# A change to a kernel

A Trainium2 kernel in raw Bass. Each change is traced through the code before it is run; then its result is given, and at the end why.

## The inputs

From the reference program:

~~~python
kernel_name = 'mk_prb_d2_jaxref_r8_c5fa6e'
~~~

The reference program's inputs, by name, type and shape:

~~~text
L0_attn_inputs: float32 [4, 1024, 128]
L0_attn_Wqkv_w: float32 [3072, 128]
L0_attn_Wqkv_b: float32 [3072]
L0_attn_Wo_w: float32 [128, 1024]
L0_attn_Wo_b: float32 [128]
L0_attn_ghost: float32 [16]
L0_ffn_w_gate: float32 [352, 128]
L0_ffn_w_up: float32 [352, 128]
L0_ffn_w_down: float32 [128, 352]
L1_attn_Wq: float32 [8, 128, 128]
L1_attn_bq: float32 [8, 128]
L1_attn_Wk: float32 [8, 128, 128]
L1_attn_bk: float32 [8, 128]
L1_attn_Wv: float32 [8, 128, 128]
L1_attn_bv: float32 [8, 128]
L1_attn_Wo: float32 [8, 128, 128]
L1_attn_bo: float32 [8, 128]
L1_attn_ln1_s: float32 [8, 128]
L1_attn_ln1_b: float32 [8, 128]
L1_attn_W1: float32 [8, 128, 512]
L1_attn_b1: float32 [8, 512]
L1_attn_W2: float32 [8, 512, 128]
L1_attn_b2: float32 [8, 128]
L1_attn_ln2_s: float32 [8, 128]
L1_attn_ln2_b: float32 [8, 128]
L1_ffn_router_w: float32 [128, 8]
L1_ffn_router_b: float32 [8]
L1_ffn_w1: float32 [8, 128, 512]
L1_ffn_b1: float32 [8, 512]
L1_ffn_w2: float32 [8, 512, 128]
L1_ffn_b2: float32 [8, 128]
~~~

## The kernel

This version passes the check below. Parts that the changes do not touch are left out, as marked.

~~~python
from contextlib import ExitStack
import concourse.bass as bass
from concourse import mybir
ALU = mybir.AluOpType
ACT = mybir.ActivationFunctionType
AX = mybir.AxisListType
F32 = mybir.dt.float32
F32R = mybir.dt.float32r
BF16 = mybir.dt.bfloat16
U32 = mybir.dt.uint32
P = 128
BATCH, SEQ, D = 4, 1024, 128
TILES = BATCH * SEQ // P
TB = SEQ // P
CH = 512
CHUNKS = BATCH * SEQ // CH
TC = CH // P
HEADS, DH = 16, 64
PAIRS = HEADS // 2
# ... lines 20 to 22 left out
LAYERS, FF, FC = 8, 512, 4
EXPERTS = 8
EPS_OUTER, EPS_LN, EPS_ATTN = 1e-5, 1e-6, 1e-6
MASKED = -1e30
UNITS_MOE = (2 * BATCH * SEQ) // CH + EXPERTS - 1
ROW = D + 4
GATE0, FIRST, X0, SECOND, GATE1 = 0, 1, 2, ROW - 2, ROW - 1
INTEGER = 1.5 * 2 ** 23
class Count:
    def __init__(self, ctx, nc, name, per_turn=0, credit=0):
        self.sem = ctx.enter_context(nc.semaphore(name))
        self.per_turn, self.credit = per_turn, credit
    def at(self, turn, n):
        return turn * self.per_turn + (n + self.credit)
def sbuf(ctx, nc, name, shape, dt=F32):
    return ctx.enter_context(nc.sbuf_tensor(name, shape, dt))
def psum(ctx, nc, name, shape, dt=F32):
    return ctx.enter_context(nc.psum_tensor(name, shape, dt))
class Chain:
    def __init__(self, eng, count, turn=0):
        self.eng, self.count, self.turn, self.n = eng, count, turn, 0
    def link(self, ins):
        self.n += 1
        ins.then_inc(self.count.sem, 1)
        self.eng.wait_ge(self.count.sem, self.count.at(self.turn, self.n))
# ... lines 48 to 51 left out
def fp4_round_trip(dve, chain, src, dst, bmax, scale, rinv, t0, t1, nb):
# ... lines 53 to 56 left out
    link = chain.link
    link(dve.tensor_reduce(bmax, blocks(src), AX.X, ALU.max, apply_absolute_value=True))
    link(dve.tensor_scalar(scale, bmax, 1.0 / 6.0, 1e-12, ALU.mult, ALU.max))
    link(dve.reciprocal(rinv, scale))
    link(dve.tensor_scalar(rinv, rinv, BELOW, None, ALU.mult))
    link(dve.tensor_tensor(blocks(t0), blocks(src), spread(rinv), ALU.mult))
    link(dve.tensor_scalar(t1.bitcast(U32), t0.bitcast(U32), EXPONENT_BITS, None, ALU.bitwise_and))
    link(dve.tensor_scalar(t1, t1, 1.0, ROUNDER, ALU.max, ALU.mult))
    link(dve.tensor_tensor(t0, t0, t1, ALU.add))
    link(dve.tensor_tensor(t0, t0, t1, ALU.subtract))
    link(dve.tensor_tensor(blocks(dst), blocks(t0), spread(scale), ALU.mult))
FP4_LINKS = 10
def make_constants(pool, k):
    pool.memset(k.ident[:], 0.0).then_inc(k.made.sem, 1)
    pool.memset(k.eps_outer[:], EPS_OUTER).then_inc(k.made.sem, 1)
# ... lines 72 to 76 left out
def make_sink(pool, k):
    pool.memset(k.sink[:], 0.0).then_inc(k.made.sem, 1)
    pool.iota(k.sink_id[:], pattern=[[CH, UNITS_MOE], [P, TC]], base=2 * BATCH * SEQ, channel_multiplier=1)        .then_inc(k.made.sem, 1)
    pool.wait_ge(k.made.sem, CONSTANTS + 3)
    for col in (FIRST, SECOND):
# ... lines 82 to 87 stand in the diff
    with ExitStack() as ctx:
        w_raw = sbuf(ctx, nc, "w_raw", [P, 3 * HEADS * DH])
        raw.w_rows = w_rows = sbuf(ctx, nc, "w_rows", [P, 6, D])
        raw.wd_rows = wd_rows = sbuf(ctx, nc, "wd_rows", [P, INNER])
        raw.bias_b = bias_b = sbuf(ctx, nc, "bias_b", [P, D])
# ... lines 93 to 99 stand in the diff
        w_max = sbuf(ctx, nc, "w_block_max", [P, 6 * D // QB])
        w_scale = sbuf(ctx, nc, "w_scale", [P, 6 * D // QB])
        w_rinv = sbuf(ctx, nc, "w_scale_inverse", [P, 6 * D // QB])
        bank = [psum(ctx, nc, f"n1_bank{i}", [P, CH]) for i in range(8)]
        GATE, DOWN = 4, 6
        def count(name):
            return Count(ctx, nc, f"n1_{name}")
        stat, aggregated, shift_links, shifted = (count(n) for n in (
            "stat", "aggregated", "shift_links", "shifted"))
        wlinks, wturned, wkept = count("weight_links"), count("weight_turned"), count("weight_kept")
        normed, turned, hi_kept, lo_kept = (count(n) for n in ("x_normed", "x_turned", "x_hi_kept", "x_lo_kept"))
        biased, w_split, const_made = count("biased"), count("qkv_weights_split"), count("attn_constants_made")
        def hold(eng, cnt, n):
            if n > 0:
                eng.wait_ge(cnt.sem, n)
        def chunk(c):
            return slice(c * CH, (c + 1) * CH)
# ... lines 117 to 121 left out
        def _(pool):
            def invert_root(b):
                at = slice(b * TB, (b + 1) * TB)
                pool.wait_ge(aggregated.sem, b + 1)
# ... lines 126 to 136 stand in the diff
            for b in range(1, BATCH):
                invert_root(b)
            make_sink(pool, k)
            pool.wait_ge(raw.loaded, 96)
            for c in range(CHUNKS):
                pool.wait_ge(normed.sem, c + 1)
                out = k.resid[:, c * TC:(c + 1) * TC, :]
                pool.tensor_tensor(out, out, bias_b[:].unsqueeze(1).broadcast_to([P, TC, D]), ALU.add)\
                    .then_inc(biased.sem, 1)
        @block.tensor
        def _(pe):
# ... lines 148 to 153 left out
            for c in range(CHUNKS):
                if c == 2:
                    turn_weights()
                pe.wait_ge(normed.sem, c + 1)
                hold(pe, lo_kept, c - 3)
                for t in range(TC):
                    ins = pe.transpose(bank[c % 4][:, t * P:(t + 1) * P], xn[:, c % 4, t, :], k.ident[:])
                ins.then_inc(turned.sem, 1)
# ... lines 162 to 166 left out
        def _(act):
            def normalise(c):
                act.wait_ge(shifted.sem, c // 2 + 1)
                hold(act, turned, c - 3)
                for t in range(TC):
                    n = c * TC + t
                    ins = act.activation(xn[:, c % 4, t, :], k.resid[:, n, :], ACT.Identity,
                                         bias=raw.shift[:, n:n + 1], scale=k.rstd[:, n:n + 1])
                ins.then_inc(normed.sem, 1)
            def keep_hi(c):
                act.wait_ge(turned.sem, c + 1)
                act.activation(k.x_hi[:, chunk(c)], bank[c % 4][:], ACT.Copy).then_inc(hi_kept.sem, 1)
# ... lines 179 to 185 left out
            act.activation(raw.w_hi[:], w_raw[:], ACT.Copy).then_inc(w_split.sem, 1)
# ... lines 187 to 195 left out
        def _(dve):
            def statistics(b):
                dve.wait_ge(raw.x_loaded[b], 16)
                for t in range(b * TB, (b + 1) * TB):
                    dve.bn_stats(stats[:, t, :], k.resid[:, t, :]).then_inc(stat.sem, 1)
                dve.wait_ge(stat.sem, (b + 1) * TB)
                for t in range(b * TB, (b + 1) * TB):
                    ins = dve.bn_aggr(k.mv[:, t, :], stats[:, t, :])
                ins.then_inc(aggregated.sem, 1)
# ... lines 205 to 208 left out
            def low_half(c):
                dve.wait_ge(hi_kept.sem, c + 1)
                dve.tensor_tensor(k.x_lo[:, chunk(c)], bank[c % 4][:], k.x_hi[:, chunk(c)].bitcast(F32),
                                  ALU.subtract).then_inc(lo_kept.sem, 1)
# ... lines 213 to 228 left out
TURNS = BATCH * PAIRS
# ... lines 230 to 232 left out
def attention_constants(pool, nc, raw, made):
# ... lines 234 to 248 left out
    for j in range(2):
        for part, at in ((slice(0, P), 64 * j - 64), (slice(0, DH), 64 * j)):
# ... lines 251 to 261 left out
class Slots:
    def __init__(self, ctx, nc):
        self.free = [Count(ctx, nc, f"work_free{s}") for s in range(2)]
        self.place, self.filled = {}, [0, 0]
        turn = 0
        for t in range(-1, TURNS + 1):
# ... lines 268 to 274 left out
        slot, before = self.place[fill]
        if before:
            pe.wait_ge(self.free[slot].sem, before)
    def wait_done(self, pe, *fill):
        slot, before = self.place[fill]
        pe.wait_ge(self.free[slot].sem, before + 1)
    def release(self, ins, *fill):
        ins.then_inc(self.free[self.place[fill][0]].sem, 1)
def lives(t):
# ... lines 284 to 289 stand in the diff
        [("rows", t, 10)] * lives(t) + [("rows", t, 11)] * lives(t)
        + [("qk", n, 0), ("qk", n, 1)] * lives(n),
        [("rows", n, 0), ("rows", n, 1)] * lives(n) + [("neg", t, 1)] * lives(t) + [("den", t - 1, 1)] * lives(t - 1),
        [("rows", n, 2), ("rows", n, 3)] * lives(n) + [("ffn_x", n)] * lives(n)
        + [("out", t - 1, 1)] * second(t - 1),
        [("rows", n, 4), ("rows", n, 5)] * lives(n) + [("den", t, 0)] * lives(t)
        + [("ffn_up", n)] * lives(n) + [("v", n, 0)] * (lives(n) and n % 2 == 0),
        [("rows", n, 6), ("rows", n, 7)] * lives(n) + [("neg", n, 0)] * lives(n)
        + [("ffn_h", t)] * lives(t) + [("v", n, 1)] * (lives(n) and n % 2 == 0),
        [("rows", n, 8), ("rows", n, 9)] * lives(n) + [("ffn_down", t)] * lives(t) + [("out", t, 0)] * second(t),
    ]
    return [fill for step in steps for fill in step]
def attention(nc, k, raw, x):
    with ExitStack() as ctx:
# ... lines 304 to 308 left out
        v_sb = sbuf(ctx, nc, "v_sb", [P, 2, TB, 2 * P])
# ... lines 310 to 320 left out
        slots = Slots(ctx, nc)
        fin = sbuf(ctx, nc, "ffn_x_raw", [P, 2, D])
        fx = sbuf(ctx, nc, "ffn_x", [P, D])
# ... lines 324 to 332 left out
        def count(name, per):
            return Count(ctx, nc, name, per)
# ... lines 335 to 339 left out
        turned = count("neg_turned", 2)
# ... lines 341 to 364 left out
        def hold(eng, cnt, n):
            if n > 0:
                eng.wait_ge(cnt.sem, n)
# ... lines 368 to 381 left out
        def _(sp):
# ... lines 383 to 388 left out
            sp.dma_start(k.sorted_rows.rearrange("(u p t) c -> p u (t c)", t=TC, p=P),
                         flat(k.sink).unsqueeze(1).broadcast_to([P, UNITS_MOE, TC * ROW]))              .then_inc(k.rows_cleared, 16)
# ... lines 391 to 393 left out
        def _(pe):
            def project(n, halved):
# ... lines 396 to 398 left out
                for which in range(2):
# ... lines 400 to 403 left out
                    pe.matmul(to, w_lo[:, w], k.x_hi[:, x], start=False, stop=True).then_inc(projected.sem, 1)
            def rows(n, r):
# ... lines 406 to 408 left out
                slots.wait_free(pe, "rows", n, r)
# ... lines 410 to 463 left out
            def turn_neg(t, g):
                slots.wait_free(pe, "neg", t, g)
                pe.wait_ge(steps.sem, steps.at(t, 2 + 3 * g))
                pe.transpose(work[:, slots.at("neg", t, g), 0, 0:P], raw.neg_cols[:, g, :].bitcast(F32), k.ident[:])\
                  .then_inc(turned.sem, 1)
# ... lines 469 to 561 left out
        def _(act):
            def keep_high(n, halved):
                p, par = n // 8 * 2 + n % 2, n % 2
                for which, to in enumerate((q_hi, k_hi)):
                    act.wait_ge(projected.sem, projected.at(n, 2 * halved + which + 1))
                    act.activation(to[:, par, halved * CH:(halved + 1) * CH],
                                   work[:, slots.at("qk", n, halved), which, :], ACT.Identity,
                                   bias=bqk[:, which * PAIRS + p:which * PAIRS + p + 1]).then_inc(hi_out.sem, 1)
# ... lines 570 to 580 left out
            def copy_av(t, g):
# ... lines 582 to 584 left out
                act.activation(av_raw[:, g, :], av[:], ACT.Copy).then_inc(av_out.sem, 1)
            def invert(t, g):
# ... lines 587 to 590 left out
                slots.release(act.activation(rden[:], work[:, slots.at("den", t, g), 0, :], ACT.Ln,
                                             bias=ghost[:, p:p + 1]), "den", t, g)
                slots.wait_done(act, "den", t, g)
                act.activation(rden[:], rden[:], ACT.Exp, scale=-1.0).then_inc(inverted.sem, 1)
            def ffn_normalise(m):
# ... lines 596 to 598 left out
                act.activation(fx[:], fin[:, m % 2, :], ACT.Identity, bias=raw.shift[:, m:m + 1],
                               scale=k.rstd[:, m:m + 1]).then_inc(x_normed.sem, 1)
# ... lines 601 to 609 left out
            def ffn_sigmoid(m):
                act.wait_ge(clamped.sem, m + 1)
                act.activation(sig[:], sig[:], ACT.Exp, scale=-1.0).then_inc(sig_made.sem, 1)
                act.wait_ge(sig_made.sem, sig_made.at(m, 1))
                act.activation(sig[:], sig[:], ACT.Ln, bias=raw.ones[:, 0:1]).then_inc(sig_made.sem, 1)
                act.wait_ge(sig_made.sem, sig_made.at(m, 2))
                act.activation(sig[:], sig[:], ACT.Exp, scale=-1.0).then_inc(sig_made.sem, 1)
# ... lines 617 to 659 left out
        def _(dve):
# ... lines 661 to 668 left out
            def split_neg(n, g):
                chain = Chain(dve, steps, n)
                chain.n = 2 * g
                cols = raw.neg_cols[:, g, :].rearrange("p (h a) -> p h a", h=2)
                slots.wait_done(dve, "rows", n, 3 if g == 0 else 11)
                if g:
                    slots.wait_done(dve, "rows", n, 10)
# ... lines 676 to 679 left out
            def spread_neg(t, g):
                dve.wait_ge(turned.sem, turned.at(t, g + 1))
# ... lines 682 to 714 left out
            def block_scales(chain, src, top, scale, rinv, ready):
# ... lines 716 to 719 left out
                dve.tensor_scalar(rinv[:], rinv[:], BELOW, None, ALU.mult).then_inc(chain.count.sem, 1)
# ... lines 721 to 727 left out
            def ffn_binades_x(m):
                dve.wait_ge(x_pool.sem, x_pool.at(m, 1))
                hold(dve, x_turned, m)
                binades(Chain(dve, x_binade, m), fx_t[0][:], fx_t[1][:]).then_inc(x_binade.sem, 1)
# ... lines 732 to 739 left out
            def ffn_binades_h(m):
                dve.wait_ge(h_div.sem, m + 1)
                hold(dve, h_turned, m)
                binades(Chain(dve, h_links, m), fh_t[0][:], fh_t[1][:]).then_inc(h_links.sem, 1)
            def ffn_round_h(m):
                chain = Chain(dve, h_links, m)
# ... lines 746 to 756 left out
            for t in range(-1, TURNS + 1):
# ... lines 758 to 772 left out
                for step in range(2, 6):
# ... lines 774 to 780 left out
                    if step == 2 and lives(t - 1):
# ... lines 782 to 793 left out
                        ffn_binades_h(t)
                    if step == 3 and now:
                        ffn_round_h(t)
                    if step == 4 and then:
# ... lines 798 to 803 stand in the diff
                g, j, c0 = unit(u)
                n = t * UNITS + u
                pool.wait_ge(exped.sem, 2 * n + 2)
                if diagonal(u):
# ... lines 808 to 824 left out
            def ffn_divide_x(m):
                pool.wait_ge(x_scaled.sem, x_scaled.at(m, 4))
                hold(pool, x_pool, x_pool.at(m, 0))
                pool.tensor_tensor(blocks(fx_t[0][:]), blocks(fx[:]), spread(fx_rinv[:]), ALU.mult)\
                    .then_inc(x_pool.sem, 1)
            def ffn_round_x(m):
# ... lines 831 to 835 left out
                pool.tensor_tensor(blocks(fx_t[1][:]), blocks(fx_t[0][:]), spread(fx_scale[:]), ALU.mult)\
                    .then_inc(x_pool.sem, 1)
            def ffn_gate(m):
                pool.wait_ge(clamped.sem, m + 1)
                pool.tensor_tensor(gu[:, 0, :], gu[:, 0, :], gu[:, 1, :], ALU.mult).then_inc(h_made.sem, 1)
            def ffn_h(m):
                pool.wait_ge(sig_made.sem, sig_made.at(m, 3))
                pool.wait_ge(h_made.sem, h_made.at(m, 1))
                pool.tensor_tensor(fh, gu[:, 0, :], sig[:], ALU.mult).then_inc(h_made.sem, 1)
            def ffn_divide_h(m):
                pool.wait_ge(h_scaled.sem, h_scaled.at(m, 4))
                hold(pool, hq_done, m)
                pool.tensor_tensor(blocks(fh_t[0][:]), blocks(fh), spread(fh_rinv[:]), ALU.mult)\
                    .then_inc(h_div.sem, 1)
            def ffn_scale_back_h(m):
                pool.wait_ge(h_links.sem, h_links.at(m, 4))
                pool.tensor_tensor(blocks(fh_t[1][:]), blocks(fh_t[0][:]), spread(fh_scale[:]), ALU.mult)\
                    .then_inc(hq_done.sem, 1)
            ffn_divide_x(0)
            for t in range(-1, TURNS):
                for u in range(UNITS):
                    if lives(t):
                        total(t, u)
                    if u == 0 and lives(t):
                        ffn_h(t)
                    if u == 1 and lives(t + 1):
                        ffn_round_x(t + 1)
                    if u == 4 and lives(t):
                        ffn_divide_h(t)
                    if u == 7 and lives(t):
                        ffn_scale_back_h(t)
                    if u == 9 and lives(t + 1):
# ... lines 868 to 879 stand in the diff
        logits = sbuf(ctx, nc, "logits", [P, TILES, EXPERTS])
        best = sbuf(ctx, nc, "best", [P, TILES, 8])
        which = sbuf(ctx, nc, "which", [P, TILES, 8], U32)
        whichf = sbuf(ctx, nc, "which_f", [P, TILES, 2])
        number = sbuf(ctx, nc, "expert_number", [P, EXPERTS])
        unit_at = sbuf(ctx, nc, "unit_number", [P, UNITS_MOE])
        token = sbuf(ctx, nc, "token_number", [P, TILES], U32)
        earlier = sbuf(ctx, nc, "earlier_rows", [P, P], BF16)
        ones = sbuf(ctx, nc, "count_ones", [P, P], BF16)
        gap = sbuf(ctx, nc, "gap", [P, TILES])
        second = sbuf(ctx, nc, "second", [P, TILES])
        hit = [sbuf(ctx, nc, f"hit{i}", [P, TILES, EXPERTS]) for i in range(2)]
        both = sbuf(ctx, nc, "hit_both", [P, TILES + 1, EXPERTS], BF16)
        ntile = sbuf(ctx, nc, "expert_units", [P, EXPERTS])
        run = [sbuf(ctx, nc, f"unit_run{i}", [P, 4 + EXPERTS]) for i in range(2)]
        first = sbuf(ctx, nc, "first_unit", [P, EXPERTS])
        place = sbuf(ctx, nc, "place", [P, TILES, EXPERTS])
        slot = sbuf(ctx, nc, "slot_f", [P, 2, TILES])
        ended = sbuf(ctx, nc, "units_ended", [P, UNITS_MOE, EXPERTS])
        owner = sbuf(ctx, nc, "unit_owner", [P, UNITS_MOE])
        bank = [psum(ctx, nc, f"route_bank{i}", [P, CH]) for i in range(8)]
        XT, LT, LB, RANK = 0, 2, 4, 6
# ... lines 902 to 915 stand in the diff
        def chunk(c):
            return slice(c * CH, (c + 1) * CH)
        block = ctx.enter_context(nc.Block())
        @block.sync
        def _(sp):
            sp.dma_start(rw[:], router_w).then_inc(loaded.sem, 16)
            sp.dma_start(rbias[:], router_b.rearrange("(e a) -> e a", a=1)).then_inc(loaded.sem, 16)
# ... lines 923 to 951 stand in the diff
            pool.memset(both[:, TILES, :], 0.0).then_inc(made.sem, 1)
            for i in range(2):
                pool.memset(run[i][:], 0.0).then_inc(made.sem, 1)
            pool.iota(token[:], pattern=[[P, TILES]], base=0, channel_multiplier=1).then_inc(made.sem, 1)
            pool.wait_ge(made.sem, MADE + 5)
            pool.tensor_copy(k.rows[:, :, FIRST], token[:]).then_inc(made.sem, 1)
            pool.wait_ge(made.sem, MADE + 6)
# ... lines 959 to 972 stand in the diff
                ins.then_inc(turned.sem, 1)
            def turn_logits(c):
                pe.wait_ge(log_out.sem, c + 1)
                hold(pe, log_kept, c - 1)
                for t in range(TC):
                    ins = pe.transpose(bank[LB + c % 2][:, t * EXPERTS:(t + 1) * EXPERTS],
                                       logT[:, c % 2, t * P:(t + 1) * P], k.ident[0:EXPERTS, 0:EXPERTS])
                ins.then_inc(log_turned.sem, 1)
            pe.wait_ge(loaded.sem, 32)
            turn_x(0)
# ... lines 983 to 989 stand in the diff
                if c:
                    turn_logits(c - 1)
            turn_logits(CHUNKS - 1)
            rank = bank[RANK][:, 0:(TILES + 1) * EXPERTS].rearrange("p (t e) -> p t e", e=EXPERTS)
            pe.wait_ge(made.sem, MADE + 5)
            pe.wait_ge(links.sem, 4)
            pe.matmul(rank, earlier[:], both[:], start=True, stop=False)
            for t in range(TILES):
                rest = TILES - t
                ins = pe.matmul(rank[:, t + 1:, :], ones[:],
                                both[:, t:t + 1, :].broadcast_to([P, rest, EXPERTS]),
                                start=False, stop=(t == TILES - 1))
            ins.then_inc(ranked.sem, 1)
# ... lines 1003 to 1018 stand in the diff
                act.activation(logT[:, c % 2, :], bank[LT + c % 2][0:EXPERTS, :], ACT.Identity, bias=rbias[:])\
                   .then_inc(log_out.sem, 1)
            act.preload_act_table_set("natural_log_exp_and_others")
            act.wait_ge(loaded.sem, 32)
            for c in range(CHUNKS):
                normalise(c)
                if c:
                    keep(c - 1)
                if c > 1:
                    bias(c - 2)
            keep(CHUNKS - 1)
            bias(CHUNKS - 2)
            bias(CHUNKS - 1)
            act.wait_ge(links.sem, 5)
# ... lines 1033 to 1045 stand in the diff
                   .then_inc(log_kept.sem, 1)
                dve.wait_ge(log_kept.sem, c + 1)
                for t in range(c * TC, (c + 1) * TC):
                    dve.max(best[:, t, :], logits[:, t, :]).then_inc(found.sem, 1)
                dve.wait_ge(found.sem, (c + 1) * TC)
# ... lines 1051 to 1059 stand in the diff
            shape = [P, TILES, EXPERTS]
            dve.wait_ge(indexed.sem, CHUNKS)
            dve.wait_ge(made.sem, MADE + 7)
            link(dve.tensor_copy(whichf[:], which[:, :, 0:2]))
# ... lines 1064 to 1066 left out
            link(dve.tensor_tensor(both[:, 0:TILES, :], hit[0][:], hit[1][:], ALU.add))
# ... lines 1068 to 1070 left out
            link(dve.reciprocal(k.rows[:, :, GATE0], gap[:]))
            link(dve.tensor_tensor(k.rows[:, :, GATE1], second[:], k.rows[:, :, GATE0], ALU.mult))
            rank = bank[RANK][:, 0:(TILES + 1) * EXPERTS].rearrange("p (t e) -> p t e", e=EXPERTS)
            dve.wait_ge(ranked.sem, 1)
            link(dve.tensor_scalar(ntile[:], rank[:, TILES, :], 1.0 / CH, (CH - 1) / CH - 0.5 + 0.25 / CH,
                                   ALU.mult, ALU.add))
# ... lines 1077 to 1082 left out
            link(dve.scalar_tensor_tensor(out=place[:], in0=first[:].unsqueeze(1).broadcast_to(shape),
                                          scalar=float(CH), in1=rank[:, 0:TILES, :], op0=ALU.mult, op1=ALU.add))
            for i in range(2):
                link(dve.tensor_tensor(hit[i][:], hit[i][:], place[:], ALU.mult))
                link(dve.tensor_reduce(slot[:, i, :], hit[i][:], AX.X, ALU.add))
            for i in range(2):
                link(dve.tensor_scalar(k.slot_at[:, i, :], slot[:, i, :], float(ROW), float(X0 * i), ALU.mult, ALU.add))
            wide = [P, UNITS_MOE, EXPERTS]
# ... lines 1091 to 1112 left out
        sem = self.loaded[u].sem
# ... lines 1114 to 1122 left out
def linear_layers(nc, k, weights, prefetch, then):
    with ExitStack() as ctx:
# ... lines 1125 to 1128 left out
        power = sbuf(ctx, nc, "l_power", [P, TC])
# ... lines 1130 to 1151 left out
        stats = [sbuf(ctx, nc, f"l_stats{s}", [P, 2, TC, 6]) for s in range(2)]
        mv = [sbuf(ctx, nc, f"l_mv{s}", [P, 2, TC, 2]) for s in range(2)]
        var = [sbuf(ctx, nc, f"l_var{s}", [P, 2, TC]) for s in range(2)]
        rstd = [sbuf(ctx, nc, f"l_rstd{s}", [P, 2, TC]) for s in range(2)]
        bank = [psum(ctx, nc, f"l_bank{i}", [P, CH]) for i in range(8)]
        N = 2 * CHUNKS
        TURNS = LAYERS // 2
        DEPTH = CHUNKS
        def count(name, per=N):
            return Count(ctx, nc, f"l_{name}", per)
# ... lines 1162 to 1171 left out
        add = [count(f"added{s}") for s in range(2)]
# ... lines 1173 to 1226 left out
        def _(pool):
            pool.memset(eps_attn[:], EPS_ATTN).then_inc(consts.sem, 1)
            pool.memset(power[:], -0.5).then_inc(consts.sem, 1)
# ... lines 1230 to 1245 left out
            def inverse_root(o, s, m):
                if o.runs(m):
# ... lines 1248 to 1254 left out
                    pool.tensor_tensor(rstd[s][:, r, :], var[s][:, r, :], power[:], ALU.pow).then_inc(rs[s].sem, 1)
            def slot(o):
                inverse_root(o, 0, o.n - 2)
                m = o.n - 5
                if o.runs(m):
                    o.wait(out[1], m)
                    pool.sem_inc(k.passed, 1)
                    pool.tensor_copy(k.x_hi[:, cols(m)], k.state[:, cols(m)]).then_inc(s_h.sem, 1)
# ... lines 1263 to 1279 left out
                if o.runs(m):
# ... lines 1281 to 1283 left out
                    pool.tensor_scalar(q[:, m % CHUNKS, :], yk[:, m % 2, :], less[:, b:b + 1], ratio[:, b:b + 1],
                                       ALU.mult, ALU.add).then_inc(v_d.sem, 1)
# ... lines 1286 to 1371 left out
        def _(act):
            def slot(o):
# ... lines 1374 to 1391 left out
                if o.runs(m):
# ... lines 1393 to 1397 left out
                    act.activation(yk[:, m % 2, :], q[:, m % CHUNKS, :], ACT.Ln, bias=eps_attn[:],
                                   scale=tot[:, 0, b:b + 1]).then_inc(ln_a.sem, 1)
                exp(K, ek)
                if o.runs(m):
                    o.wait(ln_a, m)
                    act.activation(yk[:, m % 2, :], yk[:, m % 2, :], ACT.Exp, scale=-1.0).then_inc(y_a.sem, 1)
# ... lines 1404 to 1411 left out
                if o.runs(m):
                    o.wait(t_b[1], m)
                    act.activation(k.state[:, cols(m)], bank[SHORT][:], ACT.Identity,
                                   bias=one(m, B2N), scale=one(m, S2)).then_inc(out[1].sem, 1)
# ... lines 1416 to 1426 left out
                if o.runs(m):
# ... lines 1428 to 1430 left out
                    act.activation(x1[:, m % 2, :], bank[SHORT][:], ACT.Identity,
                                   bias=one(m, B1N), scale=one(m, S1)).then_inc(out[0].sem, 1)
# ... lines 1433 to 1436 left out
        def _(dve):
            def statistics(o, s, b_, m):
                if o.runs(m):
                    r = m % 2
                    o.wait(t_a[s], m)
                    for t in range(TC):
                        dve.bn_stats(stats[s][:, r, t, :], b_[:, t * P:(t + 1) * P]).then_inc(st[s].sem, 1)
                    o.wait(st[s], m, TC, TC)
                    dve.sem_inc(k.passed, 1)
                    for t in range(TC):
                        ins = dve.bn_aggr(mv[s][:, r, t, :], stats[s][:, r, t, :])
                    ins.then_inc(ag[s].sem, 1)
            def normalise(o, s, b_, m):
                if o.runs(m):
                    r = m % 2
                    o.wait(rs[s], m)
                    o.wait(t_b[s], m - 2)
                    for t in range(TC):
                        at = slice(t * P, t * P + P)
                        ins = dve.tensor_scalar(xhat[s][:, r, at], b_[:, at], mv[s][:, r, t, 0:1],
                                                rstd[s][:, r, t:t + 1], ALU.subtract, ALU.mult)
                    ins.then_inc(nm[s].sem, 1)
            def slot(o):
# ... lines 1460 to 1481 left out
                if o.runs(m) and m % 2:
# ... lines 1483 to 1486 left out
                    chain = Chain(dve, tiny, o.turn)
# ... lines 1488 to 1525 left out
class ExpertWeights:
    RING = 3
    COLUMN_RING = 6
# ... lines 1529 to 1533 left out
        self.rows = [sbuf(ctx, nc, f"e_rows{r}", [P, TC, ROW]) for r in range(self.RING)]
# ... lines 1535 to 1553 left out
def scatter_rows(pool, k, n):
    t, i = n // 2, n % 2
    part = slice(X0 * i, X0 * i + X0 + D)
    pool.indirect_dma_start(k.sorted_rows.rearrange("s (c a) -> (s c) a", a=1),
                            bass.IndirectOffsetOnAxis(ap=k.slot_at[:, i, t:t + 1], axis=0),
                            k.rows[:, t, part], None).then_inc(k.scattered, 16)
SCATTERS = 2 * TILES
def experts(nc, k, weights, out):
    CB1, CB2 = 0, FC
    N = UNITS_MOE
    with ExitStack() as ctx:
# ... lines 1565 to 1581 left out
        bank = [psum(ctx, nc, f"e_bank{i}", [P, CH]) for i in range(8)]
        XT, UP, DOWN, OUT = 0, 1, 5, 6
        BASE = (7, 1, 2, 3, 4)
        def count(name):
            return Count(ctx, nc, f"e_{name}")
# ... lines 1587 to 1589 left out
        x_turned, x_hi, x_lo, noted = (count(n) for n in ("x_turned", "x_high", "x_low", "rows_noted"))
# ... lines 1591 to 1595 left out
        def hold(eng, cnt, n):
            if n > 0:
                eng.wait_ge(cnt.sem, n)
# ... lines 1599 to 1617 left out
        def _(sp):
# ... lines 1619 to 1631 left out
            for c in range(CHUNKS):
                sp.wait_ge(based.sem, CHUNKS + 2 * (c + 1))
                sp.dma_start(out[c * CH:(c + 1) * CH, :].rearrange("(t p) d -> p t d", p=P),
                             k.resid[:, c * TC:(c + 1) * TC, :]).then_inc(stored.sem, 16)
# ... lines 1636 to 1646 left out
        def _(pe):
# ... lines 1648 to 1654 left out
            def up(u, parts):
                r = u % 2
                pe.wait_ge(w_low.sem, w1_by(u))
                pe.wait_ge(x_hi.sem, u + 1)
# ... lines 1659 to 1701 left out
        def _(act):
            def gelus(u, parts):
                r = u % 2
                weights.wait(act, u)
                for f in parts:
                    act.wait_ge(f1.sem, u * FC + f + 1)
                    hold(act, halved, 2 * ((u - 2) * FC + f + 1))
                    act.activation(h[:, r, f, :], bank[UP + f][:], ACT.Gelu,
                                   bias=col[u % weights.COLUMN_RING][:, CB1 + f:CB1 + f + 1]).then_inc(hg.sem, 1)
            def scale_rows(u):
# ... lines 1712 to 1714 left out
                for t in range(TC):
                    ins = act.activation(ys[:, u % 2, t, :], bank[OUT][:, t * P:(t + 1) * P], ACT.Identity,
                                         scale=gate[:, u, t:t + 1])
                ins.then_inc(scaled.sem, 1)
            def high_half(u):
                act.wait_ge(x_turned.sem, u + 1)
                hold(act, f1, (u - 1) * FC)
                act.activation(xs_hi[:, u % 2, :], bank[XT][:], ACT.Copy).then_inc(x_hi.sem, 1)
            def split_w1(u):
                weights.wait(act, u)
                hold(act, f1, (u - 1) * FC)
                act.activation(w1_hi[u % 2][:], w1_raw[u % 3][:], ACT.Copy).then_inc(w_high.sem, 1)
            def split_w2(u):
                weights.wait(act, u)
                hold(act, f2, u - 1)
                act.activation(w2_hi[u % 2][:], w2_raw[u % 3][:], ACT.Copy).then_inc(w_high.sem, 1)
            def bias(u):
# ... lines 1732 to 1752 left out
        def _(dve):
            def halves(u, parts):
                r = u % 2
                hold(dve, f2, u - 1)
                for f in parts:
                    dve.wait_ge(hg.sem, u * FC + f + 1)
                    dve.tensor_copy(h_hi[:, r, f, :], h[:, r, f, :]).then_inc(halved.sem, 1)
                    dve.wait_ge(halved.sem, 2 * (u * FC + f) + 1)
                    dve.tensor_tensor(h_lo[:, r, f, :], h[:, r, f, :], h_hi[:, r, f, :].bitcast(F32),
                                      ALU.subtract).then_inc(halved.sem, 1)
            def low_half(u):
                dve.wait_ge(x_hi.sem, u + 1)
                dve.tensor_tensor(xs_lo[:, u % 2, :], bank[XT][:], xs_hi[:, u % 2, :].bitcast(F32), ALU.subtract)\
                   .then_inc(x_lo.sem, 1)
# ... lines 1767 to 1785 left out
            for s in SLOTS:
                if here(s + 2):
                    split_w1(s + 2)
                if here(s + 1):
                    halves(s + 1, (0, 1))
                if here(s + 2):
                    low_half(s + 2)
                if here(s + 1):
                    halves(s + 1, (2, 3))
# ... lines 1795 to 1798 left out
            for c in range(CHUNKS):
                dve.wait_ge(x_turned.sem, N + c + 1)
                r = flat(k.resid[:, c * TC:(c + 1) * TC, :])
                dve.tensor_tensor(r, r, bank[BASE[c % 5]][:], ALU.add).then_inc(based.sem, 1)
            for c in range(CHUNKS):
                r = flat(k.resid[:, c * TC:(c + 1) * TC, :])
                both = slice(c * CH, (c + 1) * CH)
# ... lines 1806 to 1812 left out
def program(nc, x, wqkv, bqk, bv, wo, wo_bias, ghost, w_gate, w_up, w_down,
            l_wqkv, l_wo, l_w1, l_w2, l_columns, router_w, router_b, e_w1, e_w2, e_columns, out):
    with ExitStack() as ctx:
        k = Kept()
        k.passed = ctx.enter_context(nc.semaphore("waits_passed"))
        k.made = Count(ctx, nc, "constants_made")
        k.ident = sbuf(ctx, nc, "ident", [P, P])
        k.identb = sbuf(ctx, nc, "identb", [P, P], BF16)
        k.eps_outer = sbuf(ctx, nc, "eps_outer", [P, 1])
# ... lines 1822 to 1827 stand in the diff
        k.sink_id = sbuf(ctx, nc, "sink_id", [P, UNITS_MOE, TC], U32)
        k.sink_row = sbuf(ctx, nc, "sink_row", [P, UNITS_MOE, TC])
        k.rows_cleared = ctx.enter_context(nc.semaphore("rows_cleared"))
        k.scattered = ctx.enter_context(nc.semaphore("rows_scattered"))
        k.sorted_rows = nc.dram_tensor("sorted_rows", [UNITS_MOE * CH, ROW], F32, kind="Internal").ap()
        k.parts = nc.dram_tensor("parts", [2 * BATCH * SEQ + UNITS_MOE * CH, D], F32, kind="Internal").ap()
# ... lines 1834 to 1838 left out
        k.state = sbuf(ctx, nc, "state", [P, BATCH * SEQ])
        k.rows = sbuf(ctx, nc, "rows", [P, TILES, ROW])
        k.slot_at = sbuf(ctx, nc, "slot_at", [P, 2, TILES], U32)
        k.unit_expert = sbuf(ctx, nc, "unit_expert", [P, UNITS_MOE], U32)
# ... lines 1843 to 1857 left out
def first_buffers(ctx, nc):
    raw = Kept()
    raw.shift = sbuf(ctx, nc, "n1_shift", [P, TILES])
# ... lines 1861 to 1876 left out
    raw.x_loaded = [ctx.enter_context(nc.semaphore(f"x_loaded{b}")) for b in range(BATCH)]
# ... lines 1878 to 1928 left out
~~~

## The check

Each version is built for the chip and then run in the instruction-level simulator with its race detector on. The run must end, and the outputs must be finite and agree with the reference within bounds. A version can fail by a data race, a semaphore race, a deadlock, NaN or inf, wrong values, a read of memory that it has not written, or a refusal by the build. The simulator fills memory that was never written with NaN and refuses most reads of bytes that still belong to an earlier tile.

## Change 1, to the kernel above

~~~diff
--- before.py
+++ after.py
@@ -82,6 +82,22 @@
         pool.tensor_copy(k.sink[:, :, col], k.sink_id[:, UNITS_MOE - 1, :]).then_inc(k.made.sem, 1)
     pool.tensor_copy(k.sink_row[:], k.sink_id[:]).then_inc(k.made.sem, 1)
 CONSTANTS = 5
+def statistics_of_batch(dve, k, b):
+    for t in range(b * TB, (b + 1) * TB):
+        dve.bn_stats(k.stats[:, t % TB, :], k.resid[:, t, :]).then_inc(k.stat.sem, 1)
+    dve.wait_ge(k.stat.sem, (b + 1) * TB)
+    for t in range(b * TB, (b + 1) * TB):
+        ins = dve.bn_aggr(k.mv[:, t, :], k.stats[:, t % TB, :])
+    ins.then_inc(k.aggregated.sem, 1)
+def invert_root_of_batch(pool, k, b):
+    at = slice(b * TB, (b + 1) * TB)
+    pool.wait_ge(k.aggregated.sem, b + 1)
+    chain = Chain(pool, k.shift_links)
+    chain.n = 3 * b
+    chain.link(pool.tensor_scalar(k.var[:], k.mv[:, at, 1], EPS_OUTER, None, ALU.add))
+    chain.link(pool.tensor_tensor(k.rstd[:, at], k.var[:], k.power[:], ALU.pow))
+    chain.link(pool.tensor_tensor(k.shift[:, at], k.mv[:, at, 0], k.rstd[:, at], ALU.mult))
+    pool.tensor_scalar(k.shift[:, at], k.shift[:, at], -1.0, None, ALU.mult).then_inc(k.shifted.sem, 1)
 def flat(t):
     return t.rearrange("p t d -> p (t d)")
 def first_norm(nc, k, raw, sources):
@@ -93,7 +109,6 @@
         wq_rows = sbuf(ctx, nc, "wq_rows", [P, 6, D])
         wdq_rows = sbuf(ctx, nc, "wdq_rows", [P, INNER])
         stats = sbuf(ctx, nc, "n1_stats", [P, TILES, 6])
-        power = sbuf(ctx, nc, "n1_power", [P, TB])
         var = sbuf(ctx, nc, "n1_var", [P, TB])
         xn = sbuf(ctx, nc, "n1_x", [P, 4, TC, D])
         w_t = [sbuf(ctx, nc, f"w_fp4_tmp{i}", [P, 6 * D]) for i in range(2)]
@@ -126,11 +141,11 @@
                 chain = Chain(pool, shift_links)
                 chain.n = 3 * b
                 chain.link(pool.tensor_scalar(var[:], k.mv[:, at, 1], EPS_OUTER, None, ALU.add))
-                chain.link(pool.tensor_tensor(k.rstd[:, at], var[:], power[:], ALU.pow))
+                chain.link(pool.tensor_tensor(k.rstd[:, at], var[:], k.power[:], ALU.pow))
                 chain.link(pool.tensor_tensor(raw.shift[:, at], k.mv[:, at, 0], k.rstd[:, at], ALU.mult))
                 pool.tensor_scalar(raw.shift[:, at], raw.shift[:, at], -1.0, None, ALU.mult).then_inc(shifted.sem, 1)
             make_constants(pool, k)
-            pool.memset(power[:], -0.5).then_inc(k.made.sem, 1)
+            pool.memset(k.power[:], -0.5).then_inc(k.made.sem, 1)
             pool.wait_ge(k.made.sem, CONSTANTS + 1)
             invert_root(0)
             attention_constants(pool, nc, raw, const_made)
@@ -284,6 +299,8 @@
     return 0 <= t < TURNS
 def second(t):
     return lives(t) and t % 2 == 1
+def final(t):
+    return lives(t) and t >= TURNS - 6 and t % 2 == 0
 def fills(t):
     n = t + 1
     steps = [
@@ -798,6 +815,9 @@
                         ffn_clamp(n)
                     if step == 5 and lives(t + 2):
                         ffn_scale_x(t + 2)
+                    if step == 4 and final(t):
+                        slots.wait_done(dve, "out", t - 1, 1)
+                        statistics_of_batch(dve, k, t % 8 // 2 - 1)
         @block.gpsimd
         def _(pool):
             def total(t, u):
@@ -868,12 +888,10 @@
                         ffn_gate(t + 1)
                     if u == 11 and lives(t + 2):
                         ffn_divide_x(t + 2)
+                    if u == 11 and final(t):
+                        invert_root_of_batch(pool, k, t % 8 // 2 - 1)
 def second_norm_and_routing(nc, k, router_w, router_b, prefetch):
     with ExitStack() as ctx:
-        stats = sbuf(ctx, nc, "n2_stats", [P, TILES, 6])
-        power = sbuf(ctx, nc, "n2_power", [P, TB])
-        var = sbuf(ctx, nc, "n2_var", [P, TB])
-        shift = sbuf(ctx, nc, "n2_shift", [P, TILES])
         rw = sbuf(ctx, nc, "router_w_sb", [P, EXPERTS])
         rbias = sbuf(ctx, nc, "router_b_sb", [EXPERTS, 1])
         logT = sbuf(ctx, nc, "logits_t", [EXPERTS, 2, CH])
@@ -902,14 +920,12 @@
         def count(name):
             return Count(ctx, nc, f"r_{name}")
         loaded, made = count("loaded"), count("made")
-        stat, aggregated, shift_links, shifted = (count(n) for n in (
-            "stat", "aggregated", "shift_links", "shifted"))
-        normed, turned, kept = count("normed"), count("turned"), count("state_kept")
+        normed, turned, kept = [count(f"normed{i}") for i in range(2)], count("turned"), count("state_kept")
         logit, log_out, log_turned, log_kept = (count(n) for n in (
             "logits_ready", "logits_biased", "logits_turned", "logits_kept"))
         found, indexed, links, exped, ranked = (count(n) for n in (
             "best_found", "best_indexed", "links", "second_exped", "ranked"))
-        MADE = 3 + EXPERTS + UNITS_MOE
+        MADE = 2 + EXPERTS + UNITS_MOE
         def hold(eng, cnt, n):
             if n > 0:
                 eng.wait_ge(cnt.sem, n)
@@ -923,29 +939,19 @@
             prefetch(sp)
         @block.gpsimd
         def _(pool):
-            def invert_root(b):
-                at = slice(b * TB, (b + 1) * TB)
-                pool.wait_ge(aggregated.sem, b + 1)
-                chain = Chain(pool, shift_links)
-                chain.n = 3 * b
-                chain.link(pool.tensor_scalar(var[:], k.mv[:, at, 1], EPS_OUTER, None, ALU.add))
-                chain.link(pool.tensor_tensor(k.rstd[:, at], var[:], power[:], ALU.pow))
-                chain.link(pool.tensor_tensor(shift[:, at], k.mv[:, at, 0], k.rstd[:, at], ALU.mult))
-                pool.tensor_scalar(shift[:, at], shift[:, at], -1.0, None, ALU.mult).then_inc(shifted.sem, 1)
-            def low_half(c):
-                pool.wait_ge(kept.sem, 2 * c + 2)
+            def halves(c):
+                pool.wait_ge(kept.sem, c + 1)
+                pool.tensor_copy(k.x_hi[:, chunk(c)], k.state[:, chunk(c)]).then_inc(made.sem, 1)
+                pool.wait_ge(made.sem, MADE + 8 + c)
                 pool.tensor_tensor(k.x_lo[:, chunk(c)], k.state[:, chunk(c)], k.x_hi[:, chunk(c)].bitcast(F32),
                                    ALU.subtract)
-            pool.memset(power[:], -0.5).then_inc(made.sem, 1)
-            pool.wait_ge(made.sem, 1)
-            invert_root(0)
             pool.memset(earlier[:], 1.0).then_inc(made.sem, 1)
             pool.memset(ones[:], 1.0).then_inc(made.sem, 1)
             for e in range(EXPERTS):
                 pool.memset(number[:, e:e + 1], float(e)).then_inc(made.sem, 1)
             for u in range(UNITS_MOE):
                 pool.memset(unit_at[:, u:u + 1], float(u)).then_inc(made.sem, 1)
-            invert_root(1)
+            invert_root_of_batch(pool, k, BATCH - 1)
             pool.wait_ge(made.sem, MADE)
             pool.affine_select(out=earlier[:], in_=earlier[:], compare_op=ALU.is_ge, fill=0.0, base=-1,
                                pattern=[[1, P]], channel_multiplier=-1).then_inc(made.sem, 1)
@@ -959,14 +965,13 @@
             pool.tensor_scalar(k.rows[:, :, SECOND], k.rows[:, :, FIRST], float(BATCH * SEQ), None, ALU.add)\
                 .then_inc(made.sem, 1)
             for c in range(CHUNKS):
-                low_half(c)
-                if c in (0, 2):
-                    invert_root(c // 2 + 2)
+                halves(c)
         @block.tensor
         def _(pe):
             def turn_x(c):
-                pe.wait_ge(normed.sem, c + 1)
-                hold(pe, kept, 2 * (c - 1))
+                for by in normed:
+                    pe.wait_ge(by.sem, c + 1)
+                hold(pe, kept, c - 1)
                 for t in range(TC):
                     ins = pe.transpose(bank[XT + c % 2][:, t * P:(t + 1) * P], k.rows[:, c * TC + t, X0:X0 + D],
                                        k.ident[:])
@@ -983,7 +988,7 @@
             for c in range(CHUNKS):
                 if c + 1 < CHUNKS:
                     turn_x(c + 1)
-                pe.wait_ge(kept.sem, 2 * c + 1)
+                pe.wait_ge(kept.sem, c + 1)
                 hold(pe, log_out, c - 1)
                 pe.matmul(bank[LT + c % 2][0:EXPERTS, :], rw[:], k.state[:, chunk(c)], start=True, stop=True)\
                   .then_inc(logit.sem, 1)
@@ -1003,16 +1008,15 @@
         @block.scalar
         def _(act):
             def normalise(c):
-                act.wait_ge(shifted.sem, c // 2 + 1)
-                for t in range(TC):
+                act.wait_ge(k.shifted.sem, c // 2 + 1)
+                for t in range(2):
                     n = c * TC + t
                     ins = act.activation(k.rows[:, n, X0:X0 + D], k.resid[:, n, :], ACT.Identity,
-                                         bias=shift[:, n:n + 1], scale=k.rstd[:, n:n + 1])
-                ins.then_inc(normed.sem, 1)
+                                         bias=k.shift[:, n:n + 1], scale=k.rstd[:, n:n + 1])
+                ins.then_inc(normed[0].sem, 1)
             def keep(c):
                 act.wait_ge(turned.sem, c + 1)
                 act.activation(k.state[:, chunk(c)], bank[XT + c % 2][:], ACT.Copy).then_inc(kept.sem, 1)
-                act.activation(k.x_hi[:, chunk(c)], bank[XT + c % 2][:], ACT.Copy).then_inc(kept.sem, 1)
             def bias(c):
                 act.wait_ge(logit.sem, c + 1)
                 hold(act, log_turned, c - 1)
@@ -1033,13 +1037,13 @@
             act.activation(second[:], gap[:], ACT.Exp).then_inc(exped.sem, 1)
         @block.vector
         def _(dve):
-            def statistics(b):
-                for t in range(b * TB, (b + 1) * TB):
-                    dve.bn_stats(stats[:, t, :], k.resid[:, t, :]).then_inc(stat.sem, 1)
-                dve.wait_ge(stat.sem, (b + 1) * TB)
-                for t in range(b * TB, (b + 1) * TB):
-                    ins = dve.bn_aggr(k.mv[:, t, :], stats[:, t, :])
-                ins.then_inc(aggregated.sem, 1)
+            def normalise(c):
+                dve.wait_ge(k.shifted.sem, c // 2 + 1)
+                for t in range(2, TC):
+                    n = c * TC + t
+                    ins = dve.tensor_scalar(k.rows[:, n, X0:X0 + D], k.resid[:, n, :], k.rstd[:, n:n + 1],
+                                            k.shift[:, n:n + 1], ALU.mult, ALU.add)
+                ins.then_inc(normed[1].sem, 1)
             def best_two(c):
                 dve.wait_ge(log_turned.sem, c + 1)
                 dve.tensor_copy(flat(logits[:, c * TC:(c + 1) * TC, :]), bank[LB + c % 2][:, 0:TC * EXPERTS])\
@@ -1051,9 +1055,13 @@
                 for t in range(c * TC, (c + 1) * TC):
                     ins = dve.max_index(which[:, t, :], best[:, t, :], logits[:, t, :])
                 ins.then_inc(indexed.sem, 1)
-            for b in range(BATCH):
-                statistics(b)
+            normalise(0)
+            normalise(1)
+            statistics_of_batch(dve, k, BATCH - 1)
+            normalise(2)
             for c in range(CHUNKS):
+                if c + 3 < CHUNKS:
+                    normalise(c + 3)
                 best_two(c)
             chain = Chain(dve, links)
             link = chain.link
@@ -1822,6 +1830,12 @@
         k.resid = sbuf(ctx, nc, "resid", [P, TILES, D])
         k.mv = sbuf(ctx, nc, "mean_var", [P, TILES, 2])
         k.rstd = sbuf(ctx, nc, "rstd", [P, TILES])
+        k.shift = sbuf(ctx, nc, "second_shift", [P, TILES])
+        k.stats = sbuf(ctx, nc, "second_stats", [P, TB, 6])
+        k.var = sbuf(ctx, nc, "second_var", [P, TB])
+        k.power = sbuf(ctx, nc, "power", [P, TB])
+        k.stat, k.aggregated, k.shift_links, k.shifted = (Count(ctx, nc, f"r_{n}") for n in (
+            "stat", "aggregated", "shift_links", "shifted"))
         k.x_hi = sbuf(ctx, nc, "x_hi", [P, BATCH * SEQ], F32R)
         k.x_lo = sbuf(ctx, nc, "x_lo", [P, BATCH * SEQ], F32R)
         k.sink = sbuf(ctx, nc, "sink", [P, TC, ROW])
~~~

### Trace

1. Hunks in diff order.
 - New `statistics_of_batch` (DVE) and `invert_root_of_batch` (Pool), over `k.stats` [P,8,6], `k.mv`, `k.var`, `k.rstd`, `k.shift` and four `k` semaphores.
 - First norm: `power` becomes `k.power`.
 - `final(t)` is added. Attention DVE at step 4 gets a slot wait plus statistics; attention Pool at u == 11 gets the root.
 - Second norm: `stats`, `power`, `var`, `shift` and four counts go; `normed` becomes two counts; `kept` is incremented once a chunk; `MADE` drops by 1.
 - Pool `halves` writes `x_hi` and `x_lo`. `turn_x` and the logits matmul get new counts. ACT normalises tiles 0 and 1 of a chunk, DVE tiles 2 and 3. DVE's order is reworked.
 - `program` allocates the `k` tensors and semaphores.

2. Which batches. TURNS = 4*8 = 32. `final(t)` needs t >= 26 and even: t = 26, 28, 30. `t % 8 // 2 - 1` gives 2//2-1 = 0, 4//2-1 = 1, 6//2-1 = 2. The pair formula `n // 8 * 2 + n % 2` puts pairs 6 and 7 in turns 24..31, leaving `n % 8 // 2` for the batch: 24,25 batch 0; 26,27 batch 1; 28,29 batch 2; 30,31 batch 3. The last "out" of batch 0 is ("out",25,1), the fill awaited at t = 26; for 28 and 30 it is 27 and 29. Batch 3 is left to the second norm with `BATCH - 1`. The order 0,1,2,3 is kept on both engines.

3. Is `k.resid` complete for the batch at that point? The "out" result is in PSUM, so by the Trainium skill's PSUM page neither Pool nor a DMA can read it; the instruction that reads it must be on a PSUM-reading engine, and the adding line is left out. `wait_done` waits for `before + 1`, the release of that very fill. ("out",25,0) is filled earlier, in step 5 of `fills(25)`. The FFN works on tile m in turn m (`raw.shift[:, m:m + 1]`), so tiles 0..7 end near turn 7, 8..15 near 15, 16..23 near 23, all well before 26, 28 and 30. What instruction carries the release is unseen; the printed idiom releases on the consuming instruction.

4. Can DVE's wait at step 4 deadlock on its own later work? `fills(t)` puts ("out",t-1,1) at the end of step 2, followed by rows 4, rows 5, den and ffn_up in step 3. DVE's step 4 body already holds `ffn_clamp(n)`, which waits for ffn_up. With two slots, PE cannot have placed all those fills unless the "out" slot was freed. So the release precedes the new wait, which comes after `ffn_clamp(n)` in the same step. Later releases only raise the count. For t = 30, n = 31 still lives. Closed.

5. Pool at u == 11. At t = 26 and 28 `ffn_divide_x(t + 2)` comes first and waits on `x_scaled`, made by DVE's `ffn_scale_x(t + 2)` at step 5, after step 4's statistics; the new wait `aggregated >= b + 1` is then already met. At t = 30, t+2 = 32 is dead, so Pool waits directly. The printed Pool work that DVE may need up to step 4 (h at u 0, round at 1, divide at 4, scale back at 7, gate at 9) lies before u 11. No cycle.

6. Overwrites during attention. `k.rstd[:, 0:8]` is rewritten at t = 26, 8:16 at 28, 16:24 at 30. ACT reads `k.rstd[:, m]` in `ffn_normalise(m)`, and m is above 23 by then. The old read at m = 23 reaches Pool through x_normed, DVE's scales and `x_scaled`. `k.shift` is separate from `raw.shift`, which FFN still reads. `k.mv` columns were last read in the first norm. Closed by column ranges.

7. Chains. `stat`: 8 increments a batch, waits 8, 16, 24, 32. `shift_links`: chain.n = 3b, links at 3b+1..3b+3, per_turn 0; the fourth instruction increments `shifted`. Pool to Pool reads each have a wait, as the GPSIMD page asks. `k.var` is rewritten only after the pow of the previous batch was waited on. `k.stats` is reused through `t % TB`: batch 1's bn_stats overwrites what batch 0's bn_aggr read. Both are on DVE; Pool waits on `aggregated` and DVE waits on later Pool products such as `x_pool` and `h_div`. For batch 3, DVE first waits in `normalise(0)` in a later block. Closed.

8. `k.power` is written by `pool.memset(k.power[:], -0.5)` with the same increment of `k.made`, waited at CONSTANTS + 1. No other `k.made` count moves. All attention and second-norm readers are on Pool.

9. `MADE` = 2+8+23 = 33: earlier, ones, 8 numbers, 23 units = 33. Then affine_select 34, both 35, two runs 37, iota 38 = MADE+5, FIRST copy MADE+6, SECOND MADE+7. `halves(0)` brings MADE+8 and waits MADE+8; c = 7 gives MADE+15. DVE's MADE+7 and PE's MADE+5 hold.

10. `kept`: one increment a chunk. `turn_x(c)` rewrites bank XT + c%2 after `kept >= c - 1`, i.e. after keep(c-2), now the only reader. The matmul waits `c + 1`; c = 0 waits 1, c = 7 waits 8. `halves(c)` waits the same and reads `k.state`. The operands of its copy into F32R match the layer phase's `pool.tensor_copy(k.x_hi[...], k.state[...])`; both are in SBUF, legal for Pool. `x_lo` reads `x_hi` after the wait.

11. DVE normalise: resid*rstd + shift with shift = -mean*rstd, same as ACT's form. Two fp32 [P,1] scalars share a dtype, as the VectorE page asks. Tiles 0,1 and 2,3 of each chunk are disjoint; columns 2..129 do not meet FIRST = 1 or SECOND = 130. `turn_x` waits both counts.

12. Order in the second norm. DVE: normalise 0, 1, statistics(3), normalise 2, then c = 0: normalise 3, best_two 0; c = 4: normalise 7, best_two 4. `best_two(c)` needs turn_logits(c), which PE issues after turn_x(c+2); normalise(c+2) is already issued. ACT's bias(c) comes after normalise(c+2), keep(c+1). Chunks 6 and 7 need shifted >= 4: Pool's `invert_root_of_batch(3)` waits aggregated 4, from statistics(3), and it precedes `halves` in Pool order. No cycle.

13. Space and names: 128+192+32+32 = 384 bytes a partition, long-lived; the total cannot be formed. Four semaphores now live in every phase; their total is not visible. The names `r_stat` and so on are no longer created in the second norm, so none is doubled.

14. Weighing: no fault found. The riskiest access is DVE's bn_stats of `k.resid` inside attention, ordered by `slots.wait_done(dve, "out", t - 1, 1)`. Left over are the unseen release line and the unseen semaphore total. The forecast is a pass.

Verdict before the run: it passes the check (chance of passing: 85 in 100).

### Result

The version passed the check. It also gave the right result on a Trainium2 chip.

## Why change 1 passed

A near version failed with a data race:

~~~text
RaceCondition: Single-core race (core 0)
READ(x_hi) without proper synchronization with prior op WRITE(x_hi) which is Pool instruction #983, but this READ is only synchronized with Pool instructions through #982.
Prior Instruction I-20536 :  PL TensorCopy wait:S[r_state_kept]>=1 out=[dt.float32r@x_hi_set:[[4096, 128], [1, 512]]] in=[dt.float32@state_set:[[4096, 128], [1, 512]]]  update:S[r_made]++1
Current Instruction I-20538 :  PL TensorTensor wait:S[r_made]>=40 out=[dt.float32r@x_lo_set:[[4096, 128], [1, 512]]] in=[dt.float32@state_set:[[4096, 128], [1, 512]], dt.float32@x_hi_set:[[4096, 128], [1, 512]]] op=AluOpType.subtract 
~~~

From that version to this one:

~~~diff
--- before.py
+++ after.py
@@ -943,5 +943,5 @@
                 pool.wait_ge(kept.sem, c + 1)
                 pool.tensor_copy(k.x_hi[:, chunk(c)], k.state[:, chunk(c)]).then_inc(made.sem, 1)
-                pool.wait_ge(made.sem, MADE + 7 + c)
+                pool.wait_ge(made.sem, MADE + 8 + c)
                 pool.tensor_tensor(k.x_lo[:, chunk(c)], k.state[:, chunk(c)], k.x_hi[:, chunk(c)].bitcast(F32),
                                    ALU.subtract)
~~~

The place where it could most easily have broken is Pool's new `halves(c)`. Pool now writes `x_hi` and reads it back in its very next compute instruction, where ACT used to write it.

With UNITS_MOE = 23, `MADE = 2 + EXPERTS + UNITS_MOE` is 33. The increments after that are:
- affine_select, 34
- memset of `both`, 35
- two `run` memsets, 37
- iota, 38
- FIRST copy, 39
- SECOND, 40 (MADE + 7)

The copy of chunk 0 brings 41, and the copy of chunk c brings MADE + 8 + c. `pool.wait_ge(made.sem, MADE + 8 + c)` therefore names exactly the copy that the subtract reads.

The near version waited for MADE + 7 + c. For c = 0 that is the `wait:S[r_made]>=40` of I-20538, a value already reached by the SECOND instruction. The message says the read is synchronized only through #982, while the TensorCopy is #983. For later chunks the short wait would be met by the previous chunk's copy.

The deciding rule comes from the message and the code: a Pool read of a Pool write needs a wait that cannot be met before the write is complete, or an explicit drain. The GPSIMD page states the stale read for partitions of a different core. Here both operands span the same 128 partitions, so the page does not claim harm from the short wait, and no chip run of the near version is shown. The version with the full wait gave the right result on the chip.

The trace in hindsight. The forecast was right. Step 9 decided it: "`halves(0)` brings MADE+8 and waits MADE+8", recounted as 41.

Step 7's "DVE first waits in `normalise(0)`" closes nothing for batch 2, since that wait asks only `shifted` of 1. The order comes from `ffn_binades_h(31)` waiting `h_div` of 32, which Pool issues after the batch 2 root.

Steps 3 and 4 rest on left-out lines, namely where "out" is added and released and how slots are placed. Step 14 named the `resid` read as the riskiest access; the near run points to the `x_hi` read. The result settles the doubts about the release line and the semaphore total.

To carry over. When a write moves onto the Pool queue beside its Pool reader and counts on a shared semaphore, recount every earlier increment and check that the reader's wait is at least the write's own increment, not the one before it.
